# A change to a kernel

A Trainium2 kernel in Tile for eight cores. Each change is traced through the code before it is run; then its result is given, and at the end why.

## The inputs

From the reference program:

~~~python
kernel_name = 'mk_sandwich_d1_jaxref_r4_1d79c3'
_drawn_inputs = setup_float32
def setup_float32(seed: int=0):
    np.random.seed(seed)
    _w = jnp.asarray
    def _L0_attn_setup():
        import jax, jax.numpy as jnp
        import numpy as np
        B, S, D = (4, 512, 256)
        DK, DV = (256, 256)
        key = jax.random.key(0)
        ks = jax.random.split(key, 5)
        x = jax.random.normal(ks[0], (B, S, D), dtype=jnp.float32)
        scale = 1.0 / np.sqrt(D)
        Wq = jax.random.normal(ks[1], (D, DK), dtype=jnp.float32) * scale
        Wk = jax.random.normal(ks[2], (D, DK), dtype=jnp.float32) * scale
        Wv = jax.random.normal(ks[3], (D, DV), dtype=jnp.float32) * scale
        Wo = jax.random.normal(ks[4], (DV, DV), dtype=jnp.float32) * (1.0 / np.sqrt(DV))
        return {'x': x, 'Wq': Wq, 'Wk': Wk, 'Wv': Wv, 'Wo': Wo}
    _L0_attn_in = _L0_attn_setup()
    def _L0_ffn_setup():
        import jax, jax.numpy as jnp
        import numpy as np
        NUM_OPS, B, T, D = (8, 8, 128, 256)
        key = jax.random.key(0)
        k1, k2, k3, k4 = jax.random.split(key, 4)
        x = jax.random.normal(k1, (B, T, D), dtype=jnp.float32)
        W = jax.random.normal(k2, (NUM_OPS, D, D), dtype=jnp.float32) * 0.02
        b = jnp.zeros((NUM_OPS, D), dtype=jnp.float32)
        logits = 0.001 * jax.random.normal(k3, (NUM_OPS,), dtype=jnp.float32)
        u = jax.random.uniform(k4, (NUM_OPS,), dtype=jnp.float32, minval=1e-06, maxval=1.0 - 1e-06)
        return {'x': x, 'W': W, 'b': b, 'logits': logits, 'u': u}
    _L0_ffn_in = _L0_ffn_setup()
    _d = {'L0_attn_x': _L0_attn_in['x'], 'L0_attn_Wq': _L0_attn_in['Wq'], 'L0_attn_Wk': _L0_attn_in['Wk'], 'L0_attn_Wv': _L0_attn_in['Wv'], 'L0_attn_Wo': _L0_attn_in['Wo'], 'L0_ffn_W': _L0_ffn_in['W'], 'L0_ffn_b': _L0_ffn_in['b'], 'L0_ffn_logits': _L0_ffn_in['logits'], 'L0_ffn_u': _L0_ffn_in['u']}
    _x0 = _d['L0_attn_x']
    _d['L0_attn_x'] = jax.random.normal(jax.random.fold_in(jax.random.key(0), 1), (8, 1024, 256), dtype=_x0.dtype)
    del _x0
    return _d
def setup_float32(seed=0):
    import zlib
    import numpy as np
    out = dict(_drawn_inputs(seed))
    spreads = {'L0_ffn_b': (0.0, 0.1)}
    factors = {}
    for name, (base, spread) in spreads.items():
        noise = np.random.default_rng([zlib.crc32(name.encode()), seed]).standard_normal(out[name].shape)
        drawn = base * np.exp(spread * noise) if base else spread * noise
        out[name] = jnp.asarray(drawn.astype(out[name].dtype))
    for name, factor in factors.items():
        out[name] = (out[name] * factor).astype(out[name].dtype)
    return out
def setup_inputs():
    return {k: jnp.asarray(v).astype(jnp.bfloat16) for k, v in setup_float32(0).items()}
~~~

## The kernel

This version passes the check below.

~~~python
import ml_dtypes
import numpy as np
import concourse.bass as bass
from concourse import mybir
from concourse.libnrt import CoreAddress, get_dma_mask_from_physical, logical_to_physical_core_id
ALL = ("core_a", "core_b", "hbm")
F32 = mybir.dt.float32
BF = mybir.dt.bfloat16
AF = mybir.ActivationFunctionType
OP = mybir.AluOpType
AX = mybir.AxisListType
ENG = mybir.EngineType
EPS = 1e-5
NB = 8
BANKS = {'S': 3, 't': 2, 'u': 3}
VAR = 'COOOOOBB'
PLAN = """
bn_s 1; bn_s 0; w_tr 0 Wq; bn_a 1; bn_a 0; w_tr 1 Wk; w_cph 0 0 v; w_cph 0 1 s; bn_s 2; ln_l 0; w_cph 1 1 s
bn_s 3; w_tr 2 Wv; w_cph 1 0 s; bn_a 2; ln_e 0; c_sum wo 0 v; m_mm; w_cp 2 s; bn_a 3; h 1 v; c_sum wo 1 v
ln_l 1; h 0 v; ln_e 1; c_mean wo; m_cph 1 s; m_cph 0 v; h_tr 0; c_sub wo 0 p; pick 0; h 3 v; h_cp 0 s; b_mm 0
h 2 v; pick 1; c_sub wo 1 v; h_tr 1; pick 2; bn_s 4; b_sq; g_mm 0; h_cp 1 v; vo_mm; bn_a 4; g_cp 0 s; pick 3
bn_s 5; b_tot; g_mm 1; vo_cp s; b_th; pick 4; bn_a 5; pick 5; s_mm 0 0 0; g_cp 1 v; ln_l 2; fetch; v_mm 0
ln_e 2; s_exp 0 0; h 5 v; s_mm 1 2 1; v_cp 0 v; s_mm 1 0 0; s_exp 1 2; h 4 v; v_mm 1; bn_s 7; s_exp 1 0
mask 1; bn_s 6; h_tr 2; v_cp 1 s; bn_a 7; pv 0; h_cp 2 v; pv 1; sq 0 s; c_sum wf 0 v; pv 3; c_sum b 0 v
sq 1 s; r 0 p; bn_a 6; c_mean b; g_mm 2; c_sum wf 1 v; sq 3 s; c_sub b 0 v; r 1 p; c_mean wf; ln_l 3; x1 0
v_mm 2; g_cp 2 s; r 3 p; c_sub wf 1 v; pv 2; x1 1; ln_e 3; c_sub wf 0 p; v_cp 2 s; s_mm 2 4 1; x1 3; sq 2 s
x1_tr 0; h 6 v; s_mm 2 2 0; x1_cp 0 v; var1 3 s; r 2 p; h 7 v; wf_mm; var1 1 v; s_exp 2 4; x1_sq 0 p; x1_tr 3
r1l 3; x1 2; h_tr 3; wf_cp s; mask 2; s_mm 2 0 0; x1_cp 3 v; h_cp 3 v; r1 3; s_exp 2 2; mu2; z 3; var1 2 v
cv 0; z 0; s_exp 2 0; vm 0; x1_tr 2; y 3; g_mm 3; r1c 0; r1l 2; x1_cp 2 v; r1 0; pv 4; sqy 3 v; r1 2; r1l 1
y 0; r2 3 s; z 2; g_cp 3 v; sq 4 s; x1_tr 1; pv 5; sqy 0 s; r 4 p; oa 3; x1_cp 1 s; y 2; ob 3; r1 1
s_mm 3 0 0; r2 0 s; x1 4; sq 5 s; s_mm 3 4 0; oa 0; send 3 0; sqy 2 v; s_exp 3 0; r 5 p; x1_tr 4; var1 4 v
s_mm 3 2 0; r2 2 s; ob 0; s_exp 3 4; oa 2; z 1; x1 5; v_mm 3; s_exp 3 2; send 0 1; y 1; r1l 4; x1_tr 5; ob 2
s_mm 3 6 0; x1_cp 4 v; v_cp 3 s; x1_cp 5 v; sqy 1 v; r1 4; z 4; send 2 2; s_exp 3 6; z 5; y 4; r2 1 p
var1 5 s; pv 7; sqy 4 v; r1l 5; o 1; r2 4 s; r1 5; pv 6; send 1 3; oa 4; sq 7 s; y 5; ob 4; r 7 s; sqy 5 v
sq 6 s; send 4 4; x1 7; r2 5 s; r 6 p; x1_tr 7; var1 7 s; oa 5; x1 6; ob 5; x1_cp 7 s; r1l 7; zn 7; ok 0
sdc 7; send 5 5; var1 6 s; ok 1; rw 7; ok 2; sd 7 v; ok 3; r1l 6; ok 4; zb 7; x1_tr 6; ok 5; sqz 7; x1_cp 6 v
sdc 6; zn 6; r2 7 s; rw 6; sd 6 s; on 7; zb 6; send 7 6; sqz 6; r2 6 s; on 6; send 6 7
"""
R_MIN, R_MAX, LR_MIN = 1e-18, 1e18, 1e-6
SAFE = 87.0
SHIFT = 1.0 / 256
V_EXP = 37
SPLIT = 2
SEMS = ((0, 0), (1, 1), (2, 2), (3, 3), (4, 4), (5, 5), (6, 7), (8, 9))
S_OK, S_LOCAL, N_SEMS = 10, 11, 12
V_SCALE = 2.0 ** -V_EXP
def _eps_columns():
    total = 256 * EPS
    a = np.float32(np.sqrt(total) * 0.98).astype(ml_dtypes.bfloat16)
    b = np.float32(np.sqrt(total - float(a) ** 2)).astype(ml_dtypes.bfloat16)
    return float(a), float(b)
EC = _eps_columns()
def input_shard_spec():
    return {"L0_attn_x": (ALL, None, None)}
def kernel(tc, ins, outs):
    nc = tc.nc
    x, out = ins["L0_attn_x"], outs[0]
    with (
        tc.sbuf_pool(name="const", bufs=1) as cp,
        tc.psum_pool(name="ps_s", bufs=BANKS["S"]) as ps_s,
        tc.psum_pool(name="ps_t", bufs=BANKS["t"]) as ps_t,
        tc.psum_pool(name="ps_u", bufs=BANKS["u"]) as ps_u,
    ):
        def sb(shape, dtype, name):
            return cp.tile(shape, dtype, name=name)
        xv = x[0].rearrange("(i p) d -> p i d", p=128)
        x_sb = sb([128, NB, 258], BF, "x_sb")
        nc.vector.memset(x_sb[:, :, 256:257], 0.0)
        wsb = {n: sb([128, 2, 256], BF, n) for n in ("Wq", "Wk", "Wv", "Wo")}
        wv = {n: ins["L0_attn_" + n].rearrange("(c p) e -> p c e", p=128) for n in wsb}
        lu = sb([1, 2, 8], BF, "lu")
        order = [int(step.split()[1]) for step in PLAN.replace("\n", ";").split(";") if step.strip().startswith("send")]
        every = [None] * NB
        for pos, i in enumerate(order):
            m = 8 if SEMS[pos][0] == SEMS[pos][1] else 4
            every[i] = [sb([128, m, 256], BF, f"every{i}_{q}") for q in range(8 // m)]
        nc.scalar.preload_act_table_set("natural_log_exp_and_others")
        for n in ("x0", "Wq", "Wk", "x1", "Wv", "Wo", "x2", "x3"):
            if n[0] == "x":
                g = int(n[1])
                nc.sync.dma_start(out=x_sb[:, 2 * g:2 * g + 2, 0:256], in_=xv[:, 2 * g:2 * g + 2, :])
            else:
                nc.sync.dma_start(out=wsb[n][:], in_=wv[n])
        nc.sync.dma_start(out=lu[:, 0, :], in_=ins["L0_ffn_u"][None, :])
        nc.sync.dma_start(out=lu[:, 1, :], in_=ins["L0_ffn_logits"][None, :])
        warm = sb([128, 512], BF, "warm")
        nc.vector.memset(warm[:], 0.0)
        ident = sb([128, 128], BF, "ident")
        nc.gpsimd.memset(ident[:], 0.0)
        nc.gpsimd.affine_select(out=ident[:], in_=ident[:], compare_op=OP.not_equal, fill=1.0,
                                base=0, pattern=[[-1, 128]], channel_multiplier=1)
        neg = sb([128, 128], BF, "neg")
        nc.gpsimd.memset(neg[:], 0.0)
        nc.gpsimd.affine_select(out=neg[:], in_=neg[:], compare_op=OP.is_ge, fill=-1e30,
                                base=0, pattern=[[1, 128]], channel_multiplier=-1)
        cdiag = sb([128, 128], BF, "cdiag")
        coff = sb([128, 128], BF, "coff")
        nc.gpsimd.memset(cdiag[:], -1.0 / 256)
        nc.gpsimd.affine_select(out=cdiag[:], in_=cdiag[:], compare_op=OP.not_equal, fill=255.0 / 256,
                                base=0, pattern=[[-1, 128]], channel_multiplier=1)
        nc.gpsimd.memset(coff[:], -1.0 / 256)
        eps_t = sb([128, 1], F32, "eps_t")
        nc.vector.memset(eps_t[:], EPS)
        mh = sb([128, 1], F32, "mh")
        nc.vector.memset(mh[:], -0.5)
        v_sb = sb([128, NB, 258], BF, "v_sb")
        nc.vector.memset(v_sb[:, :, 256:257], EC[0] * V_SCALE)
        nc.vector.memset(v_sb[:, :, 257:258], EC[1] * V_SCALE)
        y_sb = sb([128, NB, 258], BF, "y_sb")
        nc.vector.memset(y_sb[:, :, 256:257], EC[0])
        nc.vector.memset(y_sb[:, :, 257:258], EC[1])
        wps = ps_s.tile([128, 512], F32, name="S")
        for _ in range(5):
            nc.tensor.matmul(wps[:], warm[:, 0:128], warm[:], start=True, stop=True)
        def evac(eng, dst, src, scale=None):
            if eng == "v":
                if scale is None:
                    nc.vector.tensor_copy(out=dst, in_=src)
                else:
                    nc.vector.tensor_scalar(out=dst, in0=src, scalar1=scale, scalar2=None, op0=OP.mult)
            elif scale is None:
                nc.scalar.copy(out=dst, in_=src)
            else:
                nc.scalar.activation(out=dst, in_=src, func=AF.Copy, scale=scale)
        back = sb([128, 1], F32, "back")
        nc.vector.memset(back[:], float(V_EXP * np.log(2)))
        def rsqrt(eng, dst, src, key, v_exp=0):
            if eng == "p":
                nc.gpsimd.tensor_tensor(out=dst, in0=src, in1=mh[:], op=OP.pow)
            else:
                lv = sb([128, src.shape[1]], F32, "lv" + key)
                nc.scalar.activation(out=lv[:], in_=src, func=AF.Ln, scale=4.0 ** v_exp)
                nc.scalar.activation(out=dst, in_=lv[:], func=AF.Exp, scale=-0.5, bias=back[:] if v_exp else 0.0)
        wT = sb([128, 3, 2, 256], BF, "wT")
        m_sb = sb([128, 2, 256], BF, "m_sb")
        woc = sb([128, 2, 256], BF, "woc")
        wvo = sb([128, 2, 256], BF, "wvo")
        hT = sb([128, 2, 1024], BF, "hT")
        gT = sb([128, 2, 1024], BF, "gT")
        mv = sb([128, NB, 2], F32, "mv")
        r0 = sb([128, NB], F32, "r0")
        wf_raw = sb([128, 2, 256], BF, "wf_raw")
        b_raw = sb([128, 1, 256], BF, "b_raw")
        wfc = sb([128, 2, 256], BF, "wfc")
        wf = sb([128, 2, 258], BF, "wf")
        nc.vector.memset(wf[:, :, 256:258], 0.0)
        bcb = sb([128, 1, 258], BF, "bcb")
        nc.vector.memset(bcb[:, :, 256:257], EC[0])
        nc.vector.memset(bcb[:, :, 257:258], EC[1])
        pT = [sb([128, 2 * g + 2, 256], BF, f"pT{g}") for g in range(4)]
        x1s = sb([128, NB, 258], BF, "x1s")
        col = {n: sb([128, NB], F32, "c_" + n) for n in ("ssq", "r", "sq1", "r1", "sq2", "r2")}
        T = {}
        C = {"wo": (woc, wsb["Wo"][:]), "wf": (wfc, wf_raw[:]), "b": (bcb, b_raw[:])}
        def at(n, i):
            return col[n][:, i:i + 1]
        def w_tr(j, n):
            T["w", j] = pt = ps_t.tile([128, 2, 256], BF, name="t")
            for kc in range(2):
                for dc in range(2):
                    nc.tensor.transpose(pt[:, kc, dc * 128:(dc + 1) * 128],
                                        wsb[n][:, dc, kc * 128:(kc + 1) * 128], ident[:])
        def w_cp(j, e):
            evac(e, wT[:, j], T["w", j][:])
        def w_cph(j, q, e):
            evac(e, wT[:, j, q, :], T["w", j][:, q, :])
        def m_mm():
            T["m"] = pm = ps_s.tile([128, 2, 256], F32, name="S")
            for dc in range(2):
                for kc in range(2):
                    nc.tensor.matmul(pm[:, dc, :], wT[:, 0, kc, dc * 128:(dc + 1) * 128], wT[:, 1, kc, :],
                                     start=kc == 0, stop=kc == 1)
        def m_cph(q, e):
            evac(e, m_sb[:, q, :], T["m"][:, q, :], 1.0 / 16)
        def m_cp(e):
            evac(e, m_sb[:], T["m"][:], 1.0 / 16)
        bsum = sb([128, 1], F32, "bsum")
        theta = sb([128, 1], F32, "theta")
        ones = sb([128, 128], BF, "ones")
        nc.vector.memset(ones[:], 1.0)
        ones_f = sb([128, 128], F32, "ones_f")
        nc.vector.memset(ones_f[:], 1.0)
        shift = sb([128, 128], BF, "shift")
        nc.gpsimd.memset(shift[:], 0.0)
        nc.gpsimd.affine_select(out=shift[:], in_=shift[:], compare_op=OP.not_equal, fill=-SHIFT,
                                base=0, pattern=[[-1, 128]], channel_multiplier=1)
        def b_mm(_):
            T["b"] = pm = ps_s.tile([128, 2, 256], F32, name="S")
            for dc in range(2):
                for kc in range(2):
                    nc.tensor.matmul(pm[:, dc, :], m_sb[:, kc, dc * 128:(dc + 1) * 128], m_sb[:, kc, :],
                                     start=kc == 0, stop=False)
                nc.tensor.matmul(pm[:, dc, dc * 128:(dc + 1) * 128], ident[:], shift[:], start=False, stop=True)
        def b_sq():
            jk = sb([128, 512], BF, "jb")
            nc.scalar.activation(out=jk[:], in_=T["b"][:].rearrange("p c e -> p (c e)"), func=AF.Square,
                                 accum_out=bsum[:])
        def b_tot():
            T["bt"] = t = ps_t.tile([128, 1], F32, name="t")
            nc.tensor.matmul(t[:], ones_f[:], bsum[:], start=True, stop=True)
        def b_th():
            nc.vector.tensor_scalar(out=theta[:], in0=T["bt"][:], scalar1=((SAFE / 256) ** 2 - SHIFT) ** 2, scalar2=None, op0=OP.is_le)
        cs = {n: sb([128, 2], F32, "cs" + n) for n in C}
        cm = {n: sb([128, 2], F32, "cm" + n) for n in C}
        def c_sum(key, c, e):
            jk = sb([128, 256], BF, f"jc{key}{c}")
            nc.vector.tensor_scalar(out=jk[:], in0=C[key][1][:, c, :], scalar1=1.0, scalar2=None, op0=OP.mult,
                                    op1=OP.add, accum_out=cs[key][:, c:c + 1])
        def c_mean(key):
            n = C[key][1].shape[1]
            nc.vector.tensor_scalar(out=cm[key][:, 0:n], in0=cs[key][:, 0:n], scalar1=1.0 / 256, scalar2=None, op0=OP.mult)
        def c_sub(key, c, e):
            eng = nc.vector if e == "v" else nc.gpsimd
            eng.tensor_scalar(out=C[key][0][:, c, 0:256], in0=C[key][1][:, c, :], scalar1=cm[key][:, c:c + 1],
                              scalar2=None, op0=OP.subtract)
        def vo_mm():
            T["vo"] = pm = ps_s.tile([128, 2, 256], F32, name="S")
            for dc in range(2):
                for kc in range(2):
                    nc.tensor.matmul(pm[:, dc, :], wT[:, 2, kc, dc * 128:(dc + 1) * 128], woc[:, kc, :],
                                     start=kc == 0, stop=kc == 1)
        def vo_cp(e):
            evac(e, wvo[:], T["vo"][:])
        def bn_s(i):
            T["st", i] = st = sb([128, 6], F32, f"st{i}")
            nc.vector.bn_stats(out=st[:], in_=x_sb[:, i, 0:256])
        def bn_a(i):
            nc.vector.bn_aggr(out=mv[:, i, :], in_=T["st", i][:])
        def ln_l(g):
            T["lv", g] = lv = sb([128, 2, 1], F32, f"lv{g}")
            nc.scalar.activation(out=lv[:], in_=mv[:, 2 * g:2 * g + 2, 1:2], func=AF.Ln, bias=eps_t[:], scale=1.0)
        def ln_e(g):
            nc.scalar.activation(out=r0[:, 2 * g:2 * g + 2, None], in_=T["lv", g][:], func=AF.Exp, scale=-0.5)
        def h(i, e):
            T["h", i] = t = sb([128, 256], BF, f"h{i}")
            eng = nc.vector if e == "v" else nc.gpsimd
            eng.tensor_scalar(out=t[:], in0=x_sb[:, i, 0:256], scalar1=mv[:, i, 0:1], scalar2=r0[:, i:i + 1],
                              op0=OP.subtract, op1=OP.mult)
        def h_tr(g):
            T["hT", g] = tp = ps_t.tile([128, 2, 256], BF, name="t")
            for j in range(2):
                for dc in range(2):
                    nc.tensor.transpose(tp[:, dc, j * 128:(j + 1) * 128],
                                        T["h", 2 * g + j][:, dc * 128:(dc + 1) * 128], ident[:])
        def h_cp(g, e):
            evac(e, hT[:, :, g * 256:(g + 1) * 256], T["hT", g][:])
        def g_mm(g):
            T["G", g] = pg = ps_s.tile([128, 2, 256], F32, name="S")
            for ec in range(2):
                for dc in range(2):
                    nc.tensor.matmul(pg[:, ec, :], m_sb[:, dc, ec * 128:(ec + 1) * 128],
                                     hT[:, dc, g * 256:(g + 1) * 256], start=dc == 0, stop=dc == 1)
        def g_cp(g, e):
            evac(e, gT[:, :, g * 256:(g + 1) * 256], T["G", g][:], theta[:] if g else None)
        def v_mm(g):
            T["V", g] = pv = ps_s.tile([128, 2, 256], F32, name="S")
            for j in range(2):
                i = 2 * g + j
                for dc in range(2):
                    nc.tensor.matmul(pv[:, j, :], hT[:, dc, i * 128:(i + 1) * 128], wvo[:, dc, :],
                                     start=dc == 0, stop=dc == 1)
        def v_cp(g, e):
            evac(e, v_sb[:, 2 * g:2 * g + 2, 0:256], T["V", g][:], V_SCALE)
        def s_mm(g, j, later):
            T["S", g, j] = S = ps_s.tile([128, 2, 256], F32, name="S")
            diag = j == 2 * g
            for a in range(2):
                lo = 128 * a if diag else 0
                for dc in range(2):
                    nc.tensor.matmul(S[:, a, lo:256], hT[:, dc, (j + a) * 128:(j + a + 1) * 128],
                                     gT[:, dc, g * 256 + lo:(g + 1) * 256], start=dc == 0, stop=dc == 1 and (bool(later) or not diag))
                if diag and not later:
                    nc.tensor.matmul(S[:, a, lo:lo + 128], ident[:], neg[:], start=False, stop=True)
        def s_exp(g, j):
            S, t = T["S", g, j], pT[g]
            sc = 1.0 if g else theta[:]
            if j == 2 * g:
                nc.scalar.activation(out=t[:, j, :], in_=S[:, 0, :], func=AF.Exp, scale=sc)
                nc.scalar.activation(out=t[:, j + 1, 128:256], in_=S[:, 1, 128:256], func=AF.Exp, scale=sc)
            else:
                nc.scalar.activation(out=t[:, j:j + 2, :], in_=S[:], func=AF.Exp, scale=sc)
        def mask(g):
            for a in range(2):
                d = pT[g][:, 2 * g + a, a * 128:(a + 1) * 128]
                nc.gpsimd.affine_select(out=d, in_=d, compare_op=OP.is_ge, fill=0.0, base=0,
                                        pattern=[[1, 128]], channel_multiplier=-1)
        musq = sb([128, NB, 1], F32, "musq")
        ebias = sb([128, NB, 1], F32, "ebias")
        def mu2():
            nc.gpsimd.tensor_tensor(out=musq[:], in0=mv[:, :, 0:1], in1=mv[:, :, 0:1], op=OP.mult)
            nc.gpsimd.tensor_scalar(out=ebias[:], in0=musq[:], scalar1=-1.0, scalar2=EPS, op0=OP.mult, op1=OP.add)
        def x1_sq(i, e):
            T["qT", i] = t = sb([128, 2, 128], BF, f"qT{i}")
            eng = nc.vector if e == "v" else nc.gpsimd
            eng.tensor_tensor(out=t[:], in0=T["xT", i][:], in1=T["xT", i][:], op=OP.mult)
        def cv(i):
            T["cv", i] = t = ps_t.tile([128, 1], F32, name="t")
            for dc in range(2):
                nc.tensor.matmul(t[:], T["qT", i][:, dc, :], ones[:, 0:1], start=dc == 0, stop=dc == 1)
        def vm(i):
            nc.vector.scalar_tensor_tensor(out=at("sq1", i), in0=T["cv", i][:], scalar=1.0 / 256, in1=musq[:, i, :],
                                           op0=OP.mult, op1=OP.max)
        def r1c(i):
            T["lb", i] = lv = sb([128, 1], F32, f"lb{i}")
            nc.scalar.activation(out=lv[:], in_=at("sq1", i), func=AF.Ln, bias=ebias[:, i, :], scale=1.0)
        gi = sb([1, 8], mybir.dt.uint32, "gi")
        pk = [sb([1, 8], F32, f"g{q}") for q in range(5)]
        def pick(q):
            g1, g2, g3, g4, g5 = (t[:] for t in pk)
            if q == 0:
                nc.scalar.activation(out=g1, in_=lu[:, 0, :], func=AF.Ln)
            elif q == 1:
                nc.vector.tensor_scalar(out=g2, in0=g1, scalar1=-1.0, scalar2=1e-19, op0=OP.mult, op1=OP.max)
            elif q == 2:
                nc.scalar.activation(out=g3, in_=g2, func=AF.Ln)
            elif q == 3:
                nc.vector.tensor_tensor(out=g4, in0=lu[:, 1, :], in1=g3, op=OP.subtract)
            elif q == 4:
                nc.vector.max(out=g5, in_=g4)
            else:
                nc.vector.max_index(out=gi[:], in_max=g5, in_values=g4)
        def fetch():
            idx = nc.sync.value_load(gi[0:1, 0:1], min_val=0, max_val=7)
            nc.sync.dma_start(out=wf_raw[:],
                              in_=ins["L0_ffn_W"][bass.ds(idx, 1), :, :].rearrange("o (c p) e -> p (o c) e", p=128))
            nc.sync.dma_start(out=b_raw[:, 0, :], in_=ins["L0_ffn_b"][bass.ds(idx, 1), :].broadcast_to([128, 256]))
        def wf_mm():
            T["wf"] = pw = ps_s.tile([128, 2, 256], F32, name="S")
            for dc in range(2):
                for kc in range(2):
                    nc.tensor.matmul(pw[:, dc, :], cdiag[:] if dc == kc else coff[:], wfc[:, kc, :],
                                     start=kc == 0, stop=kc == 1)
        def wf_cp(e):
            evac(e, wf[:, :, 0:256], T["wf"][:])
        def pv(i):
            g, a = divmod(i, 2)
            T["u", i] = u = ps_u.tile([128, 258], F32, name="u")
            for t in range(i + 1):
                nc.tensor.matmul(u[:], pT[g][:, t, a * 128:(a + 1) * 128], v_sb[:, t, :], start=t == 0, stop=t == i)
        def sq(i, e):
            jk = sb([128, 258], BF, f"jk{i}")
            nc.scalar.activation(out=jk[:], in_=T["u", i][:], func=AF.Square, scale=1.0 / 16, accum_out=at("ssq", i))
        def r(i, e):
            rsqrt(e, at("r", i), at("ssq", i), f"a{i}", V_EXP)
        def x1(i):
            nc.vector.scalar_tensor_tensor(out=x1s[:, i, 0:257], in0=T["u", i][:, 0:257], scalar=at("r", i),
                                           in1=x_sb[:, i, 0:257], op0=OP.mult, op1=OP.add)
        def x1_tr(i):
            T["x", i] = tp = ps_t.tile([128, 2, 128], BF, name="t")
            for dc in range(2):
                nc.tensor.transpose(tp[:, dc, :], x1s[:, i, dc * 128:(dc + 1) * 128], ident[:])
        def x1_cp(i, e):
            T["xT", i] = t = sb([128, 2, 128], BF, f"x1T{i}")
            evac(e, t[:], T["x", i][:])
        def var1(i, e):
            T["v1", i] = e
            if e == "v":
                st = sb([128, 6], F32, f"st1{i}")
                nc.vector.bn_stats(out=st[:], in_=x1s[:, i, 0:256])
                T["mv1", i] = m = sb([128, 2], F32, f"mv1{i}")
                nc.vector.bn_aggr(out=m[:], in_=st[:])
            else:
                jk = sb([128, 256], BF, f"jl{i}")
                nc.scalar.activation(out=jk[:], in_=x1s[:, i, 0:256], func=AF.Square, bias=mv[:, i, 0:1], scale=-1.0,
                                     accum_out=at("sq1", i))
        def r1l(i):
            T["lb", i] = lv = sb([128, 1], F32, f"lb{i}")
            if T["v1", i] == "v":
                nc.scalar.activation(out=lv[:], in_=T["mv1", i][:, 1:2], func=AF.Ln, bias=eps_t[:], scale=1.0)
            else:
                nc.scalar.activation(out=lv[:], in_=at("sq1", i), func=AF.Ln, bias=eps_t[:], scale=1.0 / 256)
        def r1(i):
            nc.scalar.activation(out=at("r1", i), in_=T["lb", i][:], func=AF.Exp, scale=-0.5)
        def r1p(i):
            if T["v1", i] == "v":
                src = T["mv1", i][:, 1:2]
            else:
                src = at("sq1", i)
                nc.gpsimd.tensor_scalar(out=src, in0=src, scalar1=1.0 / 256, scalar2=None, op0=OP.mult)
            if VAR[i] == "B":
                T["sdc", i] = t = sb([128, 1], BF, f"sdc{i}")
                nc.gpsimd.tensor_scalar(out=t[:], in0=src, scalar1=EPS, scalar2=0.5, op0=OP.add, op1=OP.pow)
            else:
                nc.gpsimd.tensor_scalar(out=at("r1", i), in0=src, scalar1=EPS, scalar2=-0.5, op0=OP.add, op1=OP.pow)
        def z(i):
            T["z", i] = t = ps_u.tile([128, 256], F32, name="u")
            for dc in range(2):
                nc.tensor.matmul(t[:], T["xT", i][:, dc, :], wf[:, dc, 0:256], start=dc == 0, stop=dc == 1)
        def y(i):
            nc.vector.scalar_tensor_tensor(out=y_sb[:, i, 0:256], in0=T["z", i][:], scalar=at("r1", i),
                                           in1=bcb[:, 0, 0:256], op0=OP.mult, op1=OP.add)
        def sdc(i):
            T["sdc", i] = t = sb([128, 1], BF, f"sdc{i}")
            nc.scalar.activation(out=t[:], in_=T["lb", i][:], func=AF.Exp, scale=0.5)
        def rw(i):
            T["rw", i] = t = ps_t.tile([1, 128], F32, name="t")
            nc.tensor.matmul(t[:], T["sdc", i][:], ident[:], start=True, stop=True)
        def sd(i, e):
            T["sd", i] = t = sb([1, 128], BF, f"sd{i}")
            evac(e, t[:], T["rw", i][:])
        def zn(i):
            T["z", i] = t = ps_u.tile([128, 258], F32, name="u")
            for dc in range(2):
                nc.tensor.matmul(t[:], T["xT", i][:, dc, :], wf[:, dc, :], start=dc == 0, stop=False)
        def zb(i):
            nc.tensor.matmul(T["z", i][:], T["sd", i][:], bcb[0:1, 0, :], start=False, stop=True)
        def sqz(i):
            jk = sb([128, 258], BF, f"jm{i}")
            nc.scalar.activation(out=jk[:], in_=T["z", i][:], func=AF.Square, scale=1.0 / 16, accum_out=at("sq2", i))
        def on(i):
            nc.vector.scalar_tensor_tensor(out=every[i][0][:, 0, :], in0=T["z", i][:, 0:256], scalar=at("r2", i),
                                           in1=x1s[:, i, 0:256], op0=OP.mult, op1=OP.add)
        def sqy(i, e):
            jk = sb([128, 258], BF, f"jm{i}")
            if e == "v":
                nc.vector.tensor_tensor_reduce(out=jk[:], in0=y_sb[:, i, :], in1=y_sb[:, i, :], op0=OP.mult, op1=OP.add,
                                               scale=1.0 / 256, scalar=0.0, accum_out=at("sq2", i))
                return
            nc.scalar.activation(out=jk[:], in_=y_sb[:, i, :], func=AF.Square, scale=1.0 / 16, accum_out=at("sq2", i))
        def r2(i, e):
            rsqrt(e, at("r2", i), at("sq2", i), f"c{i}")
        def oa(i):
            T["oa", i] = t = sb([128, 256], BF, f"oa{i}")
            nc.vector.tensor_scalar(out=t[:], in0=y_sb[:, i, 0:256], scalar1=at("r2", i), scalar2=None, op0=OP.mult)
        def ob(i):
            nc.gpsimd.tensor_tensor(out=every[i][0][:, 0, :], in0=T["oa", i][:], in1=x1s[:, i, 0:256], op=OP.add)
        def o(i):
            nc.vector.scalar_tensor_tensor(out=every[i][0][:, 0, :], in0=y_sb[:, i, 0:256], scalar=at("r2", i),
                                           in1=x1s[:, i, 0:256], op0=OP.mult, op1=OP.add)
        def send(i, pos):
            cc = T["cc"]
            sems = SEMS[pos]
            m = 8 // len(every[i])
            for arm in tc.SwitchCoreId([ENG.Pool, ENG.SP], n=128):
                rank = arm.logical % 8
                me = logical_to_physical_core_id(arm.logical, 0)
                if rank:
                    to = logical_to_physical_core_id(arm.logical - rank, 0)
                    peer = CoreAddress.from_physical(to)
                    cc.remote_dma(every[i][rank // m][:, rank % m, :], every[i][0][:, 0, :],
                                  remote_sem=cc.sems[sems[rank // 4]], pid=peer.pnc, routing_id=peer.rid,
                                  dma_engine_mask=get_dma_mask_from_physical(me, to), local_sem=cc.sems[S_LOCAL])
                    if pos == NB - 1:
                        cc.wait_inc(cc.sems[S_LOCAL], NB * get_dma_mask_from_physical(me, to).bit_count(),
                                    acquire_for_writing=[e[0][:, 0, :] for e in every], block_collective=True)
                    continue
                inc = [get_dma_mask_from_physical(logical_to_physical_core_id(arm.logical + q, 0), me).bit_count()
                       for q in range(8)]
                cc.wait_entry_barrier(synchronizes=[e[:] for e in every[i]])
                if pos < NB - 1 and SEMS[pos + 1] == sems:
                    continue
                done = [q for q in range(pos + 1) if SEMS[q] == sems]
                for q, e in enumerate(every[i]):
                    cc.wait_inc(cc.sems[sems[q]], len(done) * sum(inc[max(q * m, 1):(q + 1) * m]),
                                acquire=[every[order[p]][q][:] for p in done])
                    for p in done:
                        rows = slice(order[p] * 128, (order[p] + 1) * 128)
                        for c, d in [(0, 4), (4, 8)] if p < SPLIT else [(0, m)]:
                            nc.sync.dma_start(
                                out=out[q * m + c:q * m + d, rows, :].rearrange("r p f -> p r f"),
                                in_=every[order[p]][q][:, c:d, :])
        okt = [sb([128, NB, 1], F32, f"ok{q}") for q in range(3)]
        okc = sb([128, 1], F32, "okc")
        okb = sb([128, 1], BF, "okb")
        ok_mine = sb([128, 2], F32, "ok_mine")
        nc.vector.memset(ok_mine[:], 0.0)
        ok_all = sb([128, 8, 2], F32, "ok_all")
        def ok(q):
            if q == 0:
                nc.vector.tensor_scalar(out=okt[0][:], in0=col["r"][:, :, None], scalar1=R_MIN, scalar2=theta[:],
                                        op0=OP.is_ge, op1=OP.mult)
            elif q == 1:
                nc.vector.scalar_tensor_tensor(out=okt[1][:], in0=col["r"][:, :, None], scalar=R_MAX, in1=okt[0][:],
                                               op0=OP.is_le, op1=OP.mult)
            elif q == 2:
                nc.vector.scalar_tensor_tensor(out=okt[2][:], in0=x1s[:, :, 256:257], scalar=LR_MIN, in1=okt[1][:],
                                               op0=OP.is_ge, op1=OP.mult, accum_out=okc[:])
                nc.vector.tensor_copy(out=okb[:], in_=okc[:])
            elif q == 3:
                T["ok"] = t = ps_t.tile([128, 1], F32, name="t")
                nc.tensor.matmul(t[:], ones[:], okb[:], start=True, stop=True)
            elif q == 4:
                nc.vector.tensor_scalar(out=ok_mine[:, 0:1], in0=T["ok"][:], scalar1=float(128 * NB), scalar2=None,
                                        op0=OP.is_ge)
            else:
                inc = T["cc"].remote_dma_broadcast_einops(ok_all[:], ok_mine[:], remote_sem=T["cc"].sems[S_OK],
                                                          repeat="R p f -> S p R f")
                T["ok_inc"] = inc
        fns = {n: f for n, f in locals().items() if callable(f)}
        with tc.collective(replica_groups=[list(range(8))], shared_outs=[h_[:] for e in every for h_ in e] + [ok_all[:]],
                           sems=N_SEMS) as cc:
            T["cc"] = cc
            with tc.manual_schedule(engines={ENG.PE, ENG.Activation, ENG.DVE, ENG.Pool}):
                for step in PLAN.replace("\n", ";").split(";"):
                    if step.strip():
                        name, *args = step.split()
                        fns[name](*[int(q) if q.isdigit() else q for q in args])
                cc.wait_inc(cc.sems[S_OK], T["ok_inc"], acquire=[ok_all[:]])
        bad = sb([1, 1], F32, "bad")
        nc.vector.tensor_reduce(out=bad[:], in_=ok_all[0:1, :, 0:1].rearrange("p r f -> p (r f)"), axis=AX.X, op=OP.min)
        badi = sb([1, 1], mybir.dt.uint32, "badi")
        nc.vector.tensor_copy(out=badi[:], in_=bad[:])
        good = nc.values_load(badi[0:1, 0:1])
        with tc.If(good == 0):
            slow_path(tc, ins, out, cp, (ps_s, ps_t, ps_u),
                      dict(ident=ident, hT=hT, m_sb=m_sb, v_sb=v_sb, x_sb=x_sb, wf=wf, bcb=bcb, mv=mv, eps_t=eps_t, back=back))
def slow_path(tc, ins, out, cp, pools, c):
    nc = tc.nc
    ps_s, ps_t, ps_u = pools
    ident, hT, v_sb, x_sb = c["ident"], c["hT"], c["v_sb"], c["x_sb"]
    with tc.sbuf_pool(name="slow", bufs=1) as sp:
        neg = sp.tile([128, 128], BF, name="sneg")
        nc.gpsimd.memset(neg[:], 0.0)
        nc.gpsimd.affine_select(out=neg[:], in_=neg[:], compare_op=OP.is_ge, fill=-1e30,
                                base=0, pattern=[[-1, 128]], channel_multiplier=1)
        res = sp.tile([128, NB, 256], BF, name="sres")
        y = sp.tile([128, 258], BF, name="sy")
        nc.vector.memset(y[:, 256:257], EC[0])
        nc.vector.memset(y[:, 257:258], EC[1])
        P = sp.tile([128, 1024], BF, name="sP")
        PT = sp.tile([128, NB, 128], BF, name="sPT")
        jk = sp.tile([128, 258], BF, name="sjk")
        x1 = sp.tile([128, 256], BF, name="sx1")
        x1T = sp.tile([128, 2, 128], BF, name="sx1T")
        col = sp.tile([128, 16], F32, name="scol")
        def rsqrt(q, bias=0.0, scale=1.0, back=0.0):
            nc.scalar.activation(out=col[:, q:q + 1], in_=col[:, q:q + 1], func=AF.Ln, bias=bias, scale=scale)
            nc.scalar.activation(out=col[:, q:q + 1], in_=col[:, q:q + 1], func=AF.Exp, scale=-0.5, bias=back)
        gT = sp.tile([128, 2, 1024], BF, name="sgT")
        for g in range(4):
            pg = ps_s.tile([128, 2, 256], F32, name="S")
            for ec in range(2):
                for dc in range(2):
                    nc.tensor.matmul(pg[:, ec, :], c["m_sb"][:, dc, ec * 128:(ec + 1) * 128],
                                     hT[:, dc, g * 256:(g + 1) * 256], start=dc == 0, stop=dc == 1)
            nc.vector.tensor_copy(out=gT[:, :, g * 256:(g + 1) * 256], in_=pg[:])
        for i in range(NB):
            L = 128 * (i + 1)
            parts = []
            for c0 in range(0, L, 512):
                w = min(512, L - c0)
                last = c0 + w == L
                S = ps_s.tile([128, 512], F32, name="S")
                for dc in range(2):
                    nc.tensor.matmul(S[:, 0:w], gT[:, dc, i * 128:(i + 1) * 128], hT[:, dc, c0:c0 + w],
                                     start=dc == 0, stop=dc == 1 and not last)
                if last:
                    nc.tensor.matmul(S[:, w - 128:w], ident[:], neg[:], start=False, stop=True)
                parts.append((S, c0, w))
            for q, (S, c0, w) in enumerate(parts):
                nc.vector.tensor_reduce(out=col[:, q:q + 1], in_=S[:, 0:w], axis=AX.X, op=OP.max, negate=True)
            if len(parts) > 1:
                nc.vector.tensor_tensor(out=col[:, 0:1], in0=col[:, 0:1], in1=col[:, 1:2], op=OP.min)
            for S, c0, w in parts:
                nc.scalar.activation(out=P[:, c0:c0 + w], in_=S[:, 0:w], func=AF.Exp, bias=col[:, 0:1], scale=1.0)
            for t in range(i + 1):
                tp = ps_t.tile([128, 128], BF, name="t")
                nc.tensor.transpose(tp[:], P[:, t * 128:(t + 1) * 128], ident[:])
                nc.vector.tensor_copy(out=PT[:, t, :], in_=tp[:])
            u = ps_u.tile([128, 258], F32, name="u")
            for t in range(i + 1):
                nc.tensor.matmul(u[:], PT[:, t, :], v_sb[:, t, :], start=t == 0, stop=t == i)
            nc.scalar.activation(out=jk[:], in_=u[:], func=AF.Square, scale=1.0 / 16, accum_out=col[:, 2:3])
            rsqrt(2, scale=4.0 ** V_EXP, back=c["back"][:])
            nc.vector.scalar_tensor_tensor(out=x1[:], in0=u[:, 0:256], scalar=col[:, 2:3], in1=x_sb[:, i, 0:256],
                                           op0=OP.mult, op1=OP.add)
            nc.scalar.activation(out=jk[:, 0:256], in_=x1[:], func=AF.Square, bias=c["mv"][:, i, 0:1], scale=-1.0,
                                 accum_out=col[:, 3:4])
            rsqrt(3, bias=c["eps_t"][:], scale=1.0 / 256)
            z = ps_u.tile([128, 256], F32, name="u")
            for dc in range(2):
                tp = ps_t.tile([128, 128], BF, name="t")
                nc.tensor.transpose(tp[:], x1[:, dc * 128:(dc + 1) * 128], ident[:])
                nc.vector.tensor_copy(out=x1T[:, dc, :], in_=tp[:])
            for dc in range(2):
                nc.tensor.matmul(z[:], x1T[:, dc, :], c["wf"][:, dc, 0:256], start=dc == 0, stop=dc == 1)
            nc.vector.scalar_tensor_tensor(out=y[:, 0:256], in0=z[:], scalar=col[:, 3:4], in1=c["bcb"][:, 0, 0:256],
                                           op0=OP.mult, op1=OP.add)
            nc.scalar.activation(out=jk[:], in_=y[:], func=AF.Square, scale=1.0 / 16, accum_out=col[:, 4:5])
            rsqrt(4)
            nc.vector.scalar_tensor_tensor(out=res[:, i, :], in0=y[:, 0:256], scalar=col[:, 4:5], in1=x1[:],
                                           op0=OP.mult, op1=OP.add)
        every = sp.tile([128, 8, NB, 256], BF, name="severy")
        with tc.collective(replica_groups=[list(range(8))], shared_outs=[every[:]], sems=1) as cc:
            inc = cc.remote_dma_broadcast_einops(every[:].rearrange("p r i d -> p r (i d)"),
                                                 res[:].rearrange("p i d -> p (i d)"), remote_sem=cc.sems[0],
                                                 repeat="R p f -> S p R f")
            cc.wait_inc(cc.sems[0], inc, acquire=[every[:]])
        for r in range(8):
            nc.sync.dma_start(out=out[r].rearrange("(i p) d -> p i d", p=128), in_=every[:, r])
~~~

## The check

Each version is built for the chip and then run in the instruction-level simulator with its race detector on. The run must end, and the outputs must be finite and agree with the reference within bounds. A version can fail by a data race, a semaphore race, a deadlock, NaN or inf, wrong values, a read of memory that it has not written, or a refusal by the build. The simulator fills memory that was never written with NaN and refuses most reads of bytes that still belong to an earlier tile. Tile gives a tile its slot at its first write; tiles of one tag take their slots in the order in which the code first writes them, while other ready work may be reordered; a deadlock over slots is found when the kernel is built.

## Change 1, to the kernel above

~~~diff
--- before.py
+++ after.py
@@ -15,26 +15,26 @@
 BANKS = {'S': 3, 't': 2, 'u': 3}
 VAR = 'COOOOOBB'
 PLAN = """
-bn_s 1; bn_s 0; w_tr 0 Wq; bn_a 1; bn_a 0; w_tr 1 Wk; w_cph 0 0 v; w_cph 0 1 s; bn_s 2; ln_l 0; w_cph 1 1 s
-bn_s 3; w_tr 2 Wv; w_cph 1 0 s; bn_a 2; ln_e 0; c_sum wo 0 v; m_mm; w_cp 2 s; bn_a 3; h 1 v; c_sum wo 1 v
-ln_l 1; h 0 v; ln_e 1; c_mean wo; m_cph 1 s; m_cph 0 v; h_tr 0; c_sub wo 0 p; pick 0; h 3 v; h_cp 0 s; b_mm 0
-h 2 v; pick 1; c_sub wo 1 v; h_tr 1; pick 2; bn_s 4; b_sq; g_mm 0; h_cp 1 v; vo_mm; bn_a 4; g_cp 0 s; pick 3
-bn_s 5; b_tot; g_mm 1; vo_cp s; b_th; pick 4; bn_a 5; pick 5; s_mm 0 0 0; g_cp 1 v; ln_l 2; fetch; v_mm 0
-ln_e 2; s_exp 0 0; h 5 v; s_mm 1 2 1; v_cp 0 v; s_mm 1 0 0; s_exp 1 2; h 4 v; v_mm 1; bn_s 7; s_exp 1 0
-mask 1; bn_s 6; h_tr 2; v_cp 1 s; bn_a 7; pv 0; h_cp 2 v; pv 1; sq 0 s; c_sum wf 0 v; pv 3; c_sum b 0 v
-sq 1 s; r 0 p; bn_a 6; c_mean b; g_mm 2; c_sum wf 1 v; sq 3 s; c_sub b 0 v; r 1 p; c_mean wf; ln_l 3; x1 0
-v_mm 2; g_cp 2 s; r 3 p; c_sub wf 1 v; pv 2; x1 1; ln_e 3; c_sub wf 0 p; v_cp 2 s; s_mm 2 4 1; x1 3; sq 2 s
-x1_tr 0; h 6 v; s_mm 2 2 0; x1_cp 0 v; var1 3 s; r 2 p; h 7 v; wf_mm; var1 1 v; s_exp 2 4; x1_sq 0 p; x1_tr 3
-r1l 3; x1 2; h_tr 3; wf_cp s; mask 2; s_mm 2 0 0; x1_cp 3 v; h_cp 3 v; r1 3; s_exp 2 2; mu2; z 3; var1 2 v
-cv 0; z 0; s_exp 2 0; vm 0; x1_tr 2; y 3; g_mm 3; r1c 0; r1l 2; x1_cp 2 v; r1 0; pv 4; sqy 3 v; r1 2; r1l 1
-y 0; r2 3 s; z 2; g_cp 3 v; sq 4 s; x1_tr 1; pv 5; sqy 0 s; r 4 p; oa 3; x1_cp 1 s; y 2; ob 3; r1 1
-s_mm 3 0 0; r2 0 s; x1 4; sq 5 s; s_mm 3 4 0; oa 0; send 3 0; sqy 2 v; s_exp 3 0; r 5 p; x1_tr 4; var1 4 v
-s_mm 3 2 0; r2 2 s; ob 0; s_exp 3 4; oa 2; z 1; x1 5; v_mm 3; s_exp 3 2; send 0 1; y 1; r1l 4; x1_tr 5; ob 2
-s_mm 3 6 0; x1_cp 4 v; v_cp 3 s; x1_cp 5 v; sqy 1 v; r1 4; z 4; send 2 2; s_exp 3 6; z 5; y 4; r2 1 p
-var1 5 s; pv 7; sqy 4 v; r1l 5; o 1; r2 4 s; r1 5; pv 6; send 1 3; oa 4; sq 7 s; y 5; ob 4; r 7 s; sqy 5 v
-sq 6 s; send 4 4; x1 7; r2 5 s; r 6 p; x1_tr 7; var1 7 s; oa 5; x1 6; ob 5; x1_cp 7 s; r1l 7; zn 7; ok 0
-sdc 7; send 5 5; var1 6 s; ok 1; rw 7; ok 2; sd 7 v; ok 3; r1l 6; ok 4; zb 7; x1_tr 6; ok 5; sqz 7; x1_cp 6 v
-sdc 6; zn 6; r2 7 s; rw 6; sd 6 s; on 7; zb 6; send 7 6; sqz 6; r2 6 s; on 6; send 6 7
+bn_s 0; bn_s 1; w_tr 1 Wk; bn_a 0; bn_a 1; w_tr 0 Wq; w_cp 1 s; bn_s 3; w_cp 0 s; bn_s 2; bn_a 3; ln_l 0
+c_sum wo 0 v; m_mm; bn_a 2; c_sum wo 1 v; ln_e 0; ln_l 1; h 0 v; ln_e 1; c_mean wo; h 1 v; w_tr 2 Wv
+c_sub wo 0 p; m_cp s; h 2 v; h_tr 0; w_cp 2 v; pick 0; h_cp 0 s; h 3 v; b_mm 0; c_sub wo 1 p; pick 1; bn_s 4
+pick 2; h_tr 1; b_sq; pick 3; g_mm 0; bn_a 4; h_cp 1 v; vo_mm; pick 4; bn_s 5; g_cp 0 s; b_tot; pick 5; g_mm 1
+vo_cp s; b_th; fetch; bn_a 5; bn_s 6; s_mm 0 0 0; ln_l 2; g_cp 1 v; v_mm 0; ln_e 2; s_exp 0 0; h 4 v
+s_mm 1 2 1; bn_a 6; bn_s 7; v_cp 0 s; s_mm 1 0 0; h 5 v; s_exp 1 2; bn_a 7; h_tr 2; s_exp 1 0; pv 0; mask 1
+h_cp 2 v; v_mm 1; sq 0 s; c_sum wf 0 v; g_mm 2; c_sum wf 1 v; v_cp 1 s; c_sum b 0 v; r 0 p; c_mean wf; pv 1
+c_mean b; c_sub wf 1 v; ln_l 3; c_sub wf 0 p; pv 3; g_cp 2 v; ln_e 3; sq 1 s; v_mm 2; sq 3 s; x1 0; r 1 s
+s_mm 2 0 0; h 6 v; r 3 p; h 7 v; v_cp 2 s; x1 1; pv 2; c_sub b 0 p; s_exp 2 0; x1 3; x1_tr 0; wf_mm; x1_cp 0 v
+sq 2 s; var1 3 v; x1_tr 3; x1_sq 0 p; wf_cp s; s_mm 2 4 1; x1_cp 3 v; s_mm 2 2 0; r1l 3; r 2 p; var1 1 v
+s_exp 2 4; cv 0; z 3; r1 3; vm 0; s_exp 2 2; x1 2; mask 2; z 0; h_tr 3; y 3; r1c 0; mu2; x1_tr 2; r1l 1; pv 4
+h_cp 3 v; r1 0; sqy 3 s; y 0; r1 1; v_mm 3; r2 3 p; sq 4 s; var1 2 v; sqy 0 s; g_mm 3; r 4 p; x1_cp 2 v; oa 3
+r1l 2; v_cp 3 v; pv 5; r2 0 s; ob 3; r1 2; g_cp 3 s; oa 0; x1 4; z 2; send 3 0; sq 5 s; x1_tr 1; ob 0; y 2
+s_mm 3 2 0; x1_cp 1 s; var1 4 v; sqy 2 s; x1_tr 4; r 5 p; z 1; x1_cp 4 v; s_mm 3 4 0; s_exp 3 2; r2 2 p; y 1
+r1l 4; s_mm 3 0 0; x1 5; send 0 1; s_exp 3 4; oa 2; s_mm 3 6 0; r1 4; var1 5 v; s_exp 3 0; ob 2; z 4; sqy 1 v
+s_exp 3 6; x1_tr 5; send 2 2; y 4; r1l 5; pv 7; r2 1 s; sqy 4 v; x1_cp 5 s; o 1; r2 4 s; z 5; r1 5; send 1 3
+sq 7 s; oa 4; pv 6; y 5; ob 4; r 7 s; sqy 5 s; send 4 4; x1 7; sq 6 s; r2 5 p; var1 7 v; dm 1; x1_tr 7; r 6 s
+oa 5; r1l 7; x1 6; ob 5; sdc 7; x1_cp 7 s; dm 3; rw 7; ok 0; var1 6 s; sd 7 v; zn 7; send 5 5; ok 1; x1_tr 6
+ok 2; zb 7; r1l 6; x1_cp 6 v; ok 3; sqz 7; ok 4; zn 6; ok 5; sdc 6; r2 7 s; rw 6; sd 6 s; on 7; dm 1; zb 6
+sqz 6; send 7 6; r2 6 s; on 6; send 6 7
 """
 R_MIN, R_MAX, LR_MIN = 1e-18, 1e18, 1e-6
 SAFE = 87.0
@@ -75,7 +75,7 @@
             m = 8 if SEMS[pos][0] == SEMS[pos][1] else 4
             every[i] = [sb([128, m, 256], BF, f"every{i}_{q}") for q in range(8 // m)]
         nc.scalar.preload_act_table_set("natural_log_exp_and_others")
-        for n in ("x0", "Wq", "Wk", "x1", "Wv", "Wo", "x2", "x3"):
+        for n in ("x0", "Wk", "Wq", "x1", "Wo", "Wv", "x2", "x3"):
             if n[0] == "x":
                 g = int(n[1])
                 nc.sync.dma_start(out=x_sb[:, 2 * g:2 * g + 2, 0:256], in_=xv[:, 2 * g:2 * g + 2, :])
@@ -112,6 +112,11 @@
         wps = ps_s.tile([128, 512], F32, name="S")
         for _ in range(5):
             nc.tensor.matmul(wps[:], warm[:, 0:128], warm[:], start=True, stop=True)
+        def dm(n):
+            if "dm" not in T:
+                T["dm"] = ps_s.tile([128, 512], F32, name="S")
+            for _ in range(n):
+                nc.tensor.matmul(T["dm"][:], warm[:, 0:128], warm[:], start=True, stop=True)
         def evac(eng, dst, src, scale=None):
             if eng == "v":
                 if scale is None:
@@ -204,11 +209,13 @@
         cm = {n: sb([128, 2], F32, "cm" + n) for n in C}
         def c_sum(key, c, e):
             jk = sb([128, 256], BF, f"jc{key}{c}")
-            nc.vector.tensor_scalar(out=jk[:], in0=C[key][1][:, c, :], scalar1=1.0, scalar2=None, op0=OP.mult,
-                                    op1=OP.add, accum_out=cs[key][:, c:c + 1])
-        def c_mean(key):
+            eng = nc.vector if e == "v" else nc.gpsimd
+            eng.tensor_scalar(out=jk[:], in0=C[key][1][:, c, :], scalar1=1.0, scalar2=None, op0=OP.mult,
+                              op1=OP.add, accum_out=cs[key][:, c:c + 1])
+        def c_mean(key, e="v"):
             n = C[key][1].shape[1]
-            nc.vector.tensor_scalar(out=cm[key][:, 0:n], in0=cs[key][:, 0:n], scalar1=1.0 / 256, scalar2=None, op0=OP.mult)
+            eng = nc.vector if e == "v" else nc.gpsimd
+            eng.tensor_scalar(out=cm[key][:, 0:n], in0=cs[key][:, 0:n], scalar1=1.0 / 256, scalar2=None, op0=OP.mult)
         def c_sub(key, c, e):
             eng = nc.vector if e == "v" else nc.gpsimd
             eng.tensor_scalar(out=C[key][0][:, c, 0:256], in0=C[key][1][:, c, :], scalar1=cm[key][:, c:c + 1],
~~~

### Trace

1. The diff, hunk by hunk.
 - `PLAN` is replaced. The order of all steps moves, and with it the rotation of tags `S` (3 slots), `t` (3) and `u` (3). Arguments change as well: `m_cp s` for two `m_cph`, `w_cp` for `w_cph`, `c_sub b 0 p`, `r 1 s`, `r 6 s`, `var1 3 v`. `dm` appears as a new step.
 - The load order becomes `("x0", "Wk", "Wq", "x1", "Wo", "Wv", "x2", "x3")`, with the same tiles and queue.
 - `dm(n)` is new: one `[128, 512]` F32 tile of tag `S`, written by matmuls on `warm`.
 - `c_sum` and `c_mean` gain an engine choice. They touch `cs`, `cm` and the `jc…` tiles.

2. Load order. Each DMA still fills the same tile, and the consumers name the tile. Swapping Wq with Wk and Wv with Wo alters timing only. Closed.

3. `dm`. It reads `T`, which is bound later in `kernel`; the call runs from the plan loop after `T = {}`, and `fns` is built from `locals()`, so the name is found. `warm` is set to zero by `nc.vector.memset(warm[:], 0.0)`. The output is 512 fp32, or 2048 bytes, exactly one bank, and each matmul has `start=True, stop=True`. Nothing reads the tile, as with `wps`. Legal; the slot is tested in step 5.

4. `c_sum` and `c_mean`. Every `c_sum` in the new plan passes `v`, and `c_mean` is always called without `e`, so the vector engine still runs all of them. `c_sub b 0 p` and `c_sub wo 1 p` go to GpSimd with SBUF operands only (`bcb`, `b_raw`, `woc`, `wsb["Wo"]`, `cm`). The Trainium skill's PSUM page bars GpSimd from PSUM, and the old plan already runs `c_sub wo 0 p` on GpSimd, so these are legal.

5. Does tag `S` ever wait on a later reader? First writes in order: wps, m, b, G0, vo, G1, S00, V0, S12, S10, V1, G2, V2, S20, wf, S24, S22, V3, G3, S32, S34, S30, S36, dm. Each is sure of a slot if the tile three back, and all before it, are finished; "needs" in steps 5 to 7 names that tile or its reader.
 - First trips: G0 needs wps, which has no reader. vo needs m, and `m_cp s` comes earlier. G1 needs b, and `b_sq` comes earlier.
 - Middle: V1 needs V0, and `v_cp 0 s` stands before `s_mm 1 0 0`. G2 needs S12, and `s_exp 1 2` is earlier. S20 needs V1, and `v_cp 1 s` is earlier. wf needs G2, and `g_cp 2 v` is earlier.
 - Last: S36 needs S32, and `s_exp 3 2` is earlier. dm needs S34, and `s_exp 3 4` is earlier. No `S` tile follows dm inside the plan.
 No cycle over `S`.

6. Tag `t`: w1, w0, w2, hT0, hT1, bt, hT2, x0, x3, cv0, hT3, x2, x1, x4, x5, x7, rw7, x6, ok, rw6. hT0 needs `w_cp 1 s`, earlier. bt needs `w_cp 2 v`, earlier. cv0 needs `h_cp 2 v`, earlier. x1 needs cv0, whose reader `vm 0` is earlier. rw6 needs `sd 7 v`, earlier. The rest fall the same way.

7. Tag `u`: u0, u1, u3, u2, z3, z0, u4, u5, z2, z1, z4, u7, z5, u6, zn7, zn6. u2 needs `sq 0` and `x1 0`, both earlier. u4 needs `x1 2`, which stands before `mask 2`, earlier. z1 needs `x1 4`, earlier. zn7 needs `sq 7` and `x1 7`, earlier. Slots close.

8. Does each read have its writer earlier in the plan? Front part: `m_mm` reads `wT` 0 and 1 after `w_cp 1` and `w_cp 0`. `vo_mm` reads both halves of `woc` after both `c_sub wo`. `g_cp 1 v` reads `theta` after `b_th`. `fetch` follows `pick 5`. `mask 1` precedes `pv 3` and `pv 2`, and `mask 2` precedes `pv 4`. `wf_mm` follows both `c_sub wf`. All close.

9. The block-0 variance path (`VAR[0]` is `C`). Its writer is `mu2`, which fills `musq` and `ebias`; no memset touches either, only `musq = sb(...)` and `ebias = sb(...)`. The readers are `vm`, with `in1=musq[:, i, :]`, and `r1c`, with `bias=ebias[:, i, :]`. Is `mu2` ahead of them? In the old plan, `mu2` stands in the line ending `z 3; var1 2 v`, and `vm 0` and `r1c 0` are on the next line, so it was. In the new plan the order is `cv 0; z 3; r1 3; vm 0; s_exp 2 2; x1 2; mask 2; z 0; h_tr 3; y 3; r1c 0; mu2; x1_tr 2`. `mu2` occurs once only, after both readers.

10. Can scheduling rescue that? The calls are traced in plan order, so `vm 0` is recorded against a `musq` that has no earlier writer; there is no read-after-write edge to `mu2`. The later write becomes a write-after-read, which holds `mu2` on Pool behind `vm 0` and `r1c 0`. Thus `vm 0` always reads `musq[:, 0, :]` unwritten, and `r1c 0` reads `ebias[:, 0, :]` unwritten. Each tile has its own name with `bufs=1`, so no earlier tile supplies valid bytes under that name. The tile also has no slot at that moment, since the slot comes with the first write.

11. What would follow: `sq1` column 0 takes `max` with unwritten data, `r1c 0` adds an unwritten bias before `Ln`, and `r1 0` feeds `y 0`, `sqy 0` and the output of block 0. The read itself comes first.

12. Remaining places, briefly. `r 1 s` and `r 6 s` use fresh `lva1` and `lva6` tiles. `sqy 3 s` reads `y_sb` after `y 3`. The send order is still 3, 0, 2, 1, 4, 5, 7, 6, matching `SEMS` as before, and each `send` follows its `ob`, `o` or `on`. `ok 0` follows every `r`, and `ok 2` follows `x1 6`. Nothing further is found.

13. Weighing: slots, semaphores and operands hold. The one fault, `mu2` placed after `vm 0` and `r1c 0`, occurs on every schedule and is met at the read of `musq`. NaN would be only its consequence. The forecast is a failure by a read of memory never written.

Verdict before the run: it reads memory that it has not written, or goes out of bounds (chance of passing: 3 in 100).

### Result

The version read memory that it had not written, or went out of bounds.

~~~text
concourse.bass_interp.WorkerFailure: Worker process crashed during simulation: 1 (exit code 1), 2 (exit code 1), 3 (exit code 1), 4 (exit code 1), 5 (exit code 1), 6 (exit code 1), 7 (exit code 1), 8 (exit code 1)
Worker 1 raised RuntimeError: Attempt to read data for sbuf tensor musq_215 (id: 67) accessed memory that's uninitialized
(The other workers' errors are in this exception's `raised`, and on stderr.)
~~~

## Trying a fix

Steps 9 and 10 found this fault. The message names sbuf tensor musq_215 (id: 67) as uninitialized, the `musq` read by `vm 0`. The reordered `PLAN` puts `mu2`, sole writer of `musq` and `ebias`, after `vm 0` and `r1c 0`. It must precede both.

~~~diff
--- before.py
+++ after.py
@@ -26,5 +26,5 @@
 s_mm 2 0 0; h 6 v; r 3 p; h 7 v; v_cp 2 s; x1 1; pv 2; c_sub b 0 p; s_exp 2 0; x1 3; x1_tr 0; wf_mm; x1_cp 0 v
 sq 2 s; var1 3 v; x1_tr 3; x1_sq 0 p; wf_cp s; s_mm 2 4 1; x1_cp 3 v; s_mm 2 2 0; r1l 3; r 2 p; var1 1 v
-s_exp 2 4; cv 0; z 3; r1 3; vm 0; s_exp 2 2; x1 2; mask 2; z 0; h_tr 3; y 3; r1c 0; mu2; x1_tr 2; r1l 1; pv 4
+s_exp 2 4; mu2; cv 0; z 3; r1 3; vm 0; s_exp 2 2; x1 2; mask 2; z 0; h_tr 3; y 3; r1c 0; x1_tr 2; r1l 1; pv 4
 h_cp 3 v; r1 0; sqy 3 s; y 0; r1 1; v_mm 3; r2 3 p; sq 4 s; var1 2 v; sqy 0 s; g_mm 3; r 4 p; x1_cp 2 v; oa 3
 r1l 2; v_cp 3 v; pv 5; r2 0 s; ob 3; r1 2; g_cp 3 s; oa 0; x1 4; z 2; send 3 0; sq 5 s; x1_tr 1; ob 0; y 2
~~~

With `mu2` before `cv 0`, both `musq` and `ebias` are written before `vm 0` and `r1c 0` are traced. `mu2` reads only `mv`, complete since `bn_a 7`, so on Pool it waits for nothing later. It takes no PSUM slot, and the rotations of `S`, `t` and `u` stay as traced. A recheck of the other steps finds their writers earlier. What remains is a fault hidden behind the first read, in the sends or in the values. Chance of passing: 91 in 100.

The patched version passed the check.

The run confirms the cure: once `mu2` precedes `vm 0` and `r1c 0`, the check passes, so no second fault shows in the sends or the values; the patched version was not run on a chip. Apart from the place of `mu2`, all of change 1 is kept. On Pool `mu2` now comes before `mask 2` instead of after it. No other place to mend shows in the printed code.

## Why change 1 failed

The rule comes from the stated check: a version can fail by a read of memory that it has not written. A dependency of a read on a write exists only if the write is traced first; a write traced later is merely ordered behind the read. Before the change `mu2` stood one line of `PLAN` ahead of `vm 0` and `r1c 0`.

A chip would be harmed too (not run): `vm 0` would take the maximum with whatever bytes lay there.

The trace in hindsight. The forecast before the first run was right, by the right cause. Steps 9 and 10 decided it, and both hold.

The slot claims of steps 5 and 7 hold when recounted against the plan. Steps 1 and 6 are false on tag `t`: `BANKS` gives it two slots, not three, so the tile to test each `t` tile against is the one two back. The order listed in step 6 is right, but its pairs are not: the reader to test is `w_cp 0 s` for hT0, `h_cp 0 s` for bt, `x1_cp 0 v` for cv0, `h_cp 3 v` for x1 and `x1_cp 6 v` for rw6. All of these stand earlier in the plan, and so do the readers for the other `t` tiles, so the conclusion that tag `t` closes survives. The pass of the patched version agrees with that, since the patch moves no step that writes a PSUM tile.

Step 10's remark that the tile has no slot at that moment played no part in the message. The failing run stopped at the read and left the later sends and the values untested; the patched version ran through them and passed, as step 12 would have it.

To carry over. When a plan of steps is reordered, find for each reading step what writes the bytes that it reads, and check that those writes are traced before it. Short helper steps such as `mu2` count as writers too, and a memset covers only the bytes that it fills.
